# A change to a kernel

A Trainium2 kernel in raw Bass. Each change is traced through the code before it is run; then its result is given, and at the end why.

## The inputs

From the reference program:

~~~python
kernel_name = 'mk_cond_seq_d4_seqx_r4_a05c5b'
~~~

The reference program's inputs, by name, type and shape:

~~~text
x: float32 [4, 512, 512]
cond_2048: float32 [4, 512]
pos_BxS: int32 [4, 512]
mask_1x1xSxS_ff0: float32 [1, 1, 512, 512]
L0_cond_W_ada: float32 [1024, 512]
L0_cond_b_ada: float32 [1024]
L0_cond_Wq: float32 [512, 512]
L0_cond_Wkd: float32 [128, 512]
L0_cond_Wku: float32 [128, 128]
L0_cond_Wvu: float32 [128, 128]
L0_cond_Wo: float32 [512, 512]
L1_cond_ln1_w: float32 [512]
L1_cond_ln1_tw: float32 [512, 512]
L1_cond_ln2_w: float32 [512]
L1_cond_ln2_tw: float32 [512, 512]
L1_cond_Wq: float32 [512, 512]
L1_cond_Wk: float32 [64, 512]
L1_cond_Wv: float32 [64, 512]
L1_cond_Wo: float32 [512, 512]
L1_cond_Wg: float32 [2048, 512]
L1_cond_Wu: float32 [2048, 512]
L1_cond_Wd: float32 [512, 2048]
L2_cond_Wqkv: float32 [1536, 512]
L2_cond_q_bias: float32 [512]
L2_cond_v_bias: float32 [512]
L2_cond_scale_mul_log: float32 [1, 16, 1, 1]
L2_cond_Wproj: float32 [512, 512]
L2_cond_bproj: float32 [512]
L2_cond_Wada: float32 [3072, 512]
L2_cond_bada: float32 [3072]
L2_cond_Wfc1: float32 [2048, 512]
L2_cond_bfc1: float32 [2048]
L2_cond_Wfc2: float32 [512, 2048]
L2_cond_bfc2: float32 [512]
L3_cond_W1: float32 [8, 64, 256]
L3_cond_b1: float32 [8, 256]
L3_cond_W2: float32 [8, 256, 64]
L3_cond_b2: float32 [8, 64]
L3_cond_emb_W: float32 [512, 1024]
L3_cond_emb_b: float32 [1024]
L3_cond_ln_g: float32 [512]
L3_cond_ln_b: float32 [512]
L3_cond_out_W: float32 [512, 512]
L3_cond_out_b: float32 [512]
~~~

## The kernel

This version passes the check below. Parts that the changes do not touch are left out, as marked.

~~~python
from contextlib import ExitStack
import numpy as np
import concourse.bass as bass
from concourse import mybir
F32 = mybir.dt.float32
F32R = mybir.dt.float32r
I32 = mybir.dt.int32
ALU = mybir.AluOpType
ACT = mybir.ActivationFunctionType
AX_X = mybir.AxisListType.X
P = 128
B, T, D = 4, 512, 512
C = D // P
TT = T // P
# ... lines 15 to 19 left out
NAMES = ("pe", "act", "dve", "pool")
# ... lines 21 to 23 left out
    def act(self, k, e, b, at): pass
    def dve(self, k, e, b, at): pass
    def pool(self, k, e, b, at): pass
def start_wait(k, e, at, *names, but={}):
    for name in names:
        n = at[name] - but.get(name, 0)
        if n > 0:
            e.wait_ge(k.done[name], n)
class Norm(Step):
    def __init__(s, src, A, Bias, eps, rms=False, func=None, pair=None, extra=None, early=True):
        s.early = early
        s.src, s.A, s.Bias, s.eps, s.rms, s.pair, s.extra = src, A, Bias, eps, rms, pair, extra
        s.func = func or ACT.Identity
        s.m = 0 if rms else 1
        s.n = {"pe": 1 + s.m, "dve": s.m * C + 1 + C + (C if pair else 0),
               "act": C + 1 + s.m * C + (C if pair else 0) + (C if extra else 0)}
# ... lines 40 to 88 left out
        e.activation(k.sd, k.bank(1), ACT.Sqrt, bias=s.eps, scale=1.0)\
# ... lines 90 to 108 left out
    def __init__(s, groups, mats, put_act, put_dve, width=T, only=None, load=None, ready=None):
        s.groups, s.mats, s.put_act, s.put_dve = groups, mats, put_act, put_dve
        s.widths = width if isinstance(width, list) else [width] * groups
        s.only = only if isinstance(only, list) else [only] * groups
        s.load, s.ready = load, ready
        to_act = [s.by(g) == "act" for g in range(groups)]
        s.n = {"pe": groups, "act": sum(to_act), "dve": groups - sum(to_act)}
# ... lines 116 to 137 left out
    def act(s, k, e, b, at):
        if s.n["act"]:
            start_wait(k, e, at, "act", "dve", "pe", "pool")
        for g in range(s.groups):
            if s.by(g) == "act":
                e.wait_ge(k.done["pe"], at["pe"] + g + 1)
                s.put_act(e, b, g, k.bank(g % 4)[:, 0:s.widths[g]]).then_inc(k.done["act"], 1)
# ... lines 145 to 151 left out
def joined(*parts, only=None, load=None, ready=None):
    where = [(p, g) for p in parts for g in range(p.groups)]
# ... lines 154 to 162 left out
class Angles(Step):
    def __init__(s, beside):
        s.beside = beside
# ... lines 166 to 171 left out
    def dve(s, k, e, b, at):
        start_wait(k, e, {n: at[n] - s.beside.n.get(n, 0) for n in at}, "act", "dve", "pe", "pool")
        done = [0]
        def inc(ins):
            done[0] += 1
            ins.then_inc(k.done["dve"], 1)
            e.wait_ge(k.done["dve"], at["dve"] + done[0])
# ... lines 179 to 182 left out
        for src, parts, out in ((ang, (s.C1, s.C2, s.C3), k.sint), (r, (s.C1, s.C2), k.cost)):
            inc(e.tensor_scalar(kk, src, 1 / (2 * np.pi), s.MAGIC, ALU.mult, ALU.add))
            inc(e.tensor_scalar(kk, kk, s.MAGIC, None, ALU.subtract))
            for part in parts:
                inc(e.scalar_tensor_tensor(out=r, in0=kk, scalar=-part, in1=src, op0=ALU.mult, op1=ALU.add))
                src = r
# ... lines 189 to 192 left out
    def act(s, k, e, b, at):
        start_wait(k, e, at, "act", "dve", "pe", "pool")
        e.wait_ge(k.done["dve"], at["dve"] + s.n["dve"])
        e.activation(k.sinr[:], k.sint, ACT.Sin).then_inc(k.done["act"], 1)
        e.activation(k.cosr[:], k.cost, ACT.Sin).then_inc(k.done["act"], 1)
class Ordered(Step):
    def number(s, orders):
        s.orders = orders
        s.i = {op: (name, n + 1) for name, order in orders.items() for n, op in enumerate(order)}
        s.n = {name: len(order) for name, order in orders.items()}
# ... lines 203 to 253 stand in the diff
            if kind == "mult":
# ... lines 255 to 290 stand in the diff
        for kind, index in s.orders["pe"]:
            if kind == "sum":
                for c in range(C):
                    s.wait(k, e, at, "square", (index, c))
                    mm = e.matmul(k.bank(index), k.strip[:, 4 * (C - 1 - c):4 * (C - 1 - c) + P],
                                  (k.scratch, k.hN)[index][:, c, :], start=c == 0, stop=c == C - 1)
            else:
                w, c = index
                s.wait(k, e, at, "inverse", w)
                if w:
                    s.wait(k, e, at, "scale", (0, c))
                mm = e.matmul(k.bank(2 + c), k.sinr[:, c * P:(c + 1) * P], k.Pb[:, w, :], start=True, stop=True)
            mm.then_inc(k.done["pe"], 1)
    def act(s, k, e, b, at):
        start_wait(k, e, at, "act", "dve", "pe", "pool")
# ... lines 306 to 501 stand in the diff
        s.S = NCH * B
        s.ups = 2 if gated else 1
        pe, act, dve = [], [], []
        for p in range(len(pieces)):
            dve += [("high", p), ("low", p)]
        for st in range(s.S + 1):
            if st < s.S:
                pe += [("up", (st, t, w)) for t in range(2) for w in range(s.ups)]
                for t in range(2):
                    act.append(("act", (st, t)))
                    if gated:
                        dve.append(("gate", (st, t)))
                    act.append(("hidden high", (st, t)))
                    dve.append(("hidden low", (st, t)))
                j, b = divmod(st, B)
                if j + 1 < NCH and b in (1, 2):
                    for p in range(len(pieces)):
                        if b == 1 + p % 2:
                            dve += [("high", (j + 1) * len(pieces) + p), ("low", (j + 1) * len(pieces) + p)]
            if st >= 1:
                pe += [("down", (st - 1, m)) for m in range(C)]
                dve += [("add", (st - 1, m)) for m in range(C)]
        s.number({"pe": pe, "act": act, "dve": dve})
# ... lines 525 to 528 left out
    def pe(s, k, e, b, at):
        start_wait(k, e, at, "act", "dve", "pool")
        for kind, index in s.orders["pe"]:
            if kind == "up":
# ... lines 533 to 540 left out
                mats = [m for c in range(C) for m in
                        three(*[s.up(v, j % 2, c, w, t) for v in range(2)], k.HH(q, c), k.HL(q, c))]
                for i, (lhsT, rhs) in enumerate(mats):
                    mm = e.matmul(k.bank(s.ups * t + w), lhsT, rhs, start=i == 0, stop=i == len(mats) - 1)
                mm.then_inc(k.done["pe"], 1)
            else:
# ... lines 547 to 552 left out
                mats = [mt for t in range(2) for mt in
                        three(*[s.down(v, j % 2, t, m) for v in range(2)],
                              k.hidH[:, st % 2, t, :], k.hidL[:, st % 2, t, :])]
                for i, (lhsT, rhs) in enumerate(mats):
                    mm = e.matmul(k.bank(4 + m), lhsT, rhs, start=i == 0, stop=i == len(mats) - 1)
                mm.then_inc(k.done["pe"], 1)
    def act(s, k, e, b, at):
        start_wait(k, e, at, "act", "dve", "pe", "pool")
        for kind, (st, t) in s.orders["act"]:
            if kind == "act":
                s.wait(k, e, at, "up", (st, t, 0))
                if st >= 2:
                    s.wait(k, e, at, "hidden low", (st - 2, t))
                if s.gated:
                    if st >= 1:
                        s.wait(k, e, at, "gate", (st - 1, t))
                    ins = e.activation(k.t1[:, t, :], k.bank(2 * t), ACT.Silu)
                else:
                    ins = e.activation(k.hN[:, 2 * (st % 2) + t, :], k.bank(t), ACT.Gelu_apprx_tanh,
                                       bias=s.hbias[:, 2 * (st // B) + t:2 * (st // B) + t + 1], scale=1.0)
            else:
                s.wait(k, e, at, "gate" if s.gated else "act", (st, t))
                if st >= 2:
                    s.wait(k, e, at, "down", (st - 2, C - 1))
                ins = e.activation(k.hidH[:, st % 2, t, :], k.hN[:, 2 * (st % 2) + t, :], ACT.Copy)
            ins.then_inc(k.done["act"], 1)
    def dve(s, k, e, b, at):
        start_wait(k, e, at, "act", "dve", "pe", "pool")
        for kind, index in s.orders["dve"]:
# ... lines 582 to 588 left out
            elif kind == "low":
# ... lines 590 to 592 left out
                ins = e.tensor_tensor(k.Wsplit[1][:, j % 2, o:o + w], k.staged(index, w),
                                      k.Wsplit[0][:, j % 2, o:o + w].bitcast(F32), ALU.subtract)
            elif kind == "gate":
# ... lines 596 to 600 left out
                ins = e.tensor_tensor(k.hN[:, 2 * (st % 2) + t, :], k.t1[:, t, :], k.bank(2 * t + 1), ALU.mult)
            elif kind == "hidden low":
# ... lines 603 to 606 left out
                ins = e.tensor_tensor(k.hidL[:, st % 2, t, :], k.hN[:, 2 * (st % 2) + t, :],
                                      k.hidH[:, st % 2, t, :].bitcast(F32), ALU.subtract)
            else:
# ... lines 610 to 614 left out
                ins = e.scalar_tensor_tensor(out=k.xs(q, m), in0=k.bank(4 + m),
# ... lines 616 to 620 left out
def conditioned_stack(nc, a, out):
    ctx = ExitStack()
    with ctx:
        def sb(name, shape, dt=F32):
            return ctx.enter_context(nc.sbuf_tensor("sb_" + name, shape, dt))
# ... lines 626 to 629 left out
        k.bank = lambda i: psum[:, i, :]
        x = sb("x", [P, C, B, T])
        k.hN = sb("hN", [P, C, T])
        k.t1 = sb("t1", [P, C, T])
        k.Pb = sb("Pb", [P, 2, T])
        k.sd, k.rstd = k.Pb[:, 0, :], k.Pb[:, 1, :]
        k.cosr = sb("cos", [P, T])
        k.sinr = sb("sin", [P, T])
# ... lines 638 to 646 stand in the diff
        k.sums = sb("sums", [P, 64])
        k.rsum = sb("rsum", [P, 64])
        k.smul = sb("smul", [P, C])
# ... lines 650 to 656 left out
        comb = sb("comb", [P, 6, C, B])
        def over(scope, name, shape, dt=F32):
            return scope.enter_context(nc.sbuf_tensor("sb_" + name, shape, dt))
# ... lines 660 to 689 stand in the diff
        k.staged = lambda n, w: k.WM[:, n % 2, 0:w]
        k.cost, k.sint = k.scratch[:, 0, :], k.scratch[:, 1, :]
        vbias = k.cosr[:]
        k.pos = k.bias[:, :, :].bitcast(I32)
        k.ropet = k.scratch[:, :, :]
        k.done = {n: sem(n + "_done") for n in NAMES}
        l_x, l_const, l_cond = sem("l_x"), sem("l_const"), sem("l_cond")
        l_w = [sem(f"l_w{i}") for i in range(4)]
        l_down3 = sem("l_down3")
        l_bias = [sem(f"l_bias{i}") for i in range(2)]
# ... lines 700 to 704 left out
        one = lambda b: bass.ds(b, 1)
# ... lines 706 to 708 left out
        hN = lambda b, c: k.hN[:, c, :]
        R = lambda i, c: k.R[:, i, c, :]
        COLS = [("L1_cond_ln1_w", 4), ("L1_cond_ln2_w", 4), ("L2_cond_q_bias", 4), ("L2_cond_bproj", 4),
# ... lines 712 to 717 left out
        MODB = [("L0_cond_b_ada", 0, 8), ("L2_cond_bada", 16, 24), ("L3_cond_emb_b", 40, 8)]
        def view(w, base, width, n=C):
# ... lines 720 to 726 left out
        def rows(name):
            return a[name].rearrange("(c p) m -> p c m", p=P)
        def copies(dst, scale=lambda g: 1.0, bias=None):
# ... lines 730 to 737 left out
        def residual(bias=None, gamma=None):
# ... lines 739 to 750 left out
        class Ada(Ordered):
            def __init__(s):
                pe, act = [], [("silu", 0)]
                for j in range(ADA_BLOCKS + 1):
                    if j < ADA_BLOCKS:
                        pe.append(("block", j))
                        act.append(("row", j))
                    if j >= 1:
                        pe.append(("turn", j - 1))
                act.append(("scales", 0))
                s.number({"pe": pe, "act": act, "dve": [("eps", 0), ("eps", 1)]})
            def pe(s, k, e, b, at):
                e.wait_ge(l_cond, 16)
                for kind, j in s.orders["pe"]:
                    if kind == "block":
# ... lines 766 to 771 left out
                        for c in range(C):
                            mm = e.matmul(k.bank(1 + j % 2)[0:B, :], cond[:, int(j >= 4), c, :], w[:, c, :],
                                          start=c == 0, stop=c == C - 1)
                    else:
                        if j == 0:
                            e.wait_ge(l_const, 16 * n_const)
                        s.wait(k, e, at, "row", j)
                        for t in range(4):
                            mm = e.transpose(k.bank(0)[:, B * (4 * j + t):B * (4 * j + t + 1)],
                                             k.hN[0:B, j % C, t * P:(t + 1) * P], k.ident[0:B, 0:B])
                    mm.then_inc(k.done["pe"], 1)
            def act(s, k, e, b, at):
                e.wait_ge(l_cond, 16)
                for kind, j in s.orders["act"]:
                    if kind == "silu":
                        ins = e.activation(cond[:, 1, :, :], cond[:, 0, :, :], ACT.Silu)
                    elif kind == "row":
                        s.wait(k, e, at, "block", j)
                        if j >= C:
                            s.wait(k, e, at, "turn", j - C)
                        ins = e.activation(k.hN[0:B, j % C, :], k.bank(1 + j % 2)[0:B, :], ACT.Copy)
                    else:
                        e.wait_ge(l_const, 16 * n_const)
                        ins = e.activation(k.smul[:], k.smul[:], ACT.Exp)
                    ins.then_inc(k.done["act"], 1)
            def dve(s, k, e, b, at):
                e.memset(eps5[:], 1e-5).then_inc(k.done["dve"], 1)
# ... lines 799 to 805 stand in the diff
                    done[0] += 1
                    ins.then_inc(k.done["dve"], 1)
                    e.wait_ge(k.done["dve"], at["dve"] + done[0])
                def wide(ap):
# ... lines 810 to 816 stand in the diff
                    m = mod[:, t0:t0 + n, :]
                    inc(e.tensor_scalar(m, m, 1.0, None, ALU.add))
                inc(e.tensor_tensor(comb[:, 0], mod[:, 8:12, :], wide(col["L1_cond_ln1_w"]), ALU.mult))
                inc(e.tensor_tensor(comb[:, 1], mod[:, 12:16, :], wide(col["L1_cond_ln2_w"]), ALU.mult))
                inc(e.tensor_tensor(comb[:, 2], mod[:, 20:24, :], wide(col["L2_cond_bfc2"]), ALU.mult))
                inc(e.tensor_tensor(comb[:, 5], mod[:, 16:20, :], wide(col["L2_cond_bproj"]), ALU.mult))
                inc(e.tensor_tensor(comb[:, 3], mod[:, 40:44, :], wide(col["L3_cond_ln_g"]), ALU.mult))
# ... lines 824 to 836 stand in the diff
        inv_root = float(1 / np.sqrt(np.float32(32)))
        layer0 = [
            Norm(k.xs, modc(0), modc(4), eps5[:, 0:1]),
            joined(Linear(1, lambda b, g: [(wkd[:, c, :], hsrc(c)) for c in range(C)],
                          *copies(lambda b, g: latent)),
                   Linear(C, dense(wq0, hsrc), *copies(lambda b, g: R(0, g), lambda g: inv_root)),
# ... lines 843 to 850 stand in the diff
            Linear(TT, lambda b, g: [(k.hN[:, c, g * P:(g + 1) * P], wv1[:, c, :]) for c in range(C)],
                   *put_v(1), width=64),
            Linear(C, dense(wq1, hsrc), *copies(lambda b, g: R(0, g), lambda g: 0.125)),
            Linear(1, lambda b, g: [(wk1[:, c, :], hsrc(c)) for c in range(C)], *copies(lambda b, g: R(1, 0))),
            only="act", load=(l_w[1], 64), ready=("dve", 0))
        layer1a = [
# ... lines 857 to 864 stand in the diff
        def put_v2(e, b, g, bank):
            if b == 0 and g == 0:
                e.wait_ge(l_vb, 32)
            return e.tensor_tensor(v_at(2, g), bank, vbias, ALU.add)
        layer2a = [
            Norm(k.xs, modc(24), modc(32), eps6[:, 0:1], extra=combc(5)),
            joined(Linear(TT, lambda b, g: [(k.hN[:, c, g * P:(g + 1) * P], wqkv2[:, c, 2 * D:3 * D])
                                            for c in range(C)], None, put_v2),
                   Linear(C, dense(wqkv2, hsrc), *copies(lambda b, g: R(0, g),
# ... lines 874 to 881 stand in the diff
        gelu_bias = col["L3_cond_b1"]
        def gelu_put(e, b, g, bank):
# ... lines 884 to 894 left out
        for layer, loads in ((1, [2, 1] * NCH), (2, [2] * NCH)):
# ... lines 896 to 914 left out
        for stages, looped in phases:
            starts.append(dict(total))
            for n in NAMES:
                total[n] += (B if looped else 1) * sum(st.n.get(n, 0) for st in stages)
        starts.append(dict(total))
# ... lines 920 to 926 stand in the diff
                    e.wait_ge(k.done[name], starts[p][name])
        def engine(e, name, first, last):
            for (stages, looped), start in list(zip(phases, starts))[first:last]:
                if not any(st.n.get(name, 0) or st.n == {} for st in stages):
                    continue
                per = {n: sum(st.n.get(n, 0) for st in stages) for n in NAMES}
# ... lines 933 to 944 left out
        def _(e):
# ... lines 946 to 978 left out
            for j in range(NCH):
# ... lines 980 to 983 left out
                e.dma_start(k.WM[:, j % 2, 0:C * HC].rearrange("p (c m) -> p c m", c=C),
                            rows("L2_cond_Wfc1")[:, :, j * HC:(j + 1) * HC]).then_inc(l_m[j % 2], 16)
                e.dma_start(k.WM[:, j % 2, C * HC:C * HC + 2 * D].rearrange("p (t m) -> p t m", t=2),
                            rows("L2_cond_Wfc2")[:, 2 * j:2 * j + 2, :]).then_inc(l_m[j % 2], 16)
# ... lines 988 to 994 left out
            per = sum(st.n.get("dve", 0) for st in layer3)
            for b in range(B):
                e.wait_ge(k.done["dve"], starts[L3P]["dve"] + (b + 1) * per)
# ... lines 998 to 1000 left out
        def _(e):
            e.dma_start(k.ident[:], a["ident"]).then_inc(l_const, 16)
            e.dma_start(k.ones[:], a["ones"]).then_inc(l_const, 16)
            e.dma_start(k.strip[:], a["strip"]).then_inc(l_const, 16)
            e.dma_start(perm[:], a["perm"].rearrange("w p m -> p w m")).then_inc(l_const, 16)
# ... lines 1006 to 1015 stand in the diff
            e.memset(modb[:], 0.0).then_inc(s_zero, 1)
            e.wait_ge(s_zero, 1)
            for name, t0, n in MODB:
                e.dma_start(modb[:, t0:t0 + n], a[name]).then_inc(l_const, 16)
            e.dma_start(k.bias[:], a["mask0"].rearrange("(i p) t -> p i t", p=P)).then_inc(l_bias[0], 16)
            for dst, name in ((wq0, "L0_cond_Wq"), (wkd, "L0_cond_Wkd"), (wo0, "L0_cond_Wo")):
                e.dma_start(dst, rows(name)).then_inc(l_w[0], 16)
            e.dma_start(wku, a["L0_cond_Wku"]).then_inc(l_w[0], 16)
            e.dma_start(wvu, a["L0_cond_Wvu"]).then_inc(l_w[0], 16)
            for dst, name in ((wq1, "L1_cond_Wq"), (wk1, "L1_cond_Wk"), (wv1, "L1_cond_Wv"), (wo1, "L1_cond_Wo")):
                e.dma_start(dst, rows(name)).then_inc(l_w[1], 16)
# ... lines 1027 to 1032 left out
            e.dma_start(wqkv2, rows("L2_cond_Wqkv")).then_inc(l_w[2], 16)
            e.dma_start(wo2, rows("L2_cond_Wproj")).then_inc(l_w[2], 16)
            e.dma_start(k.bias[:], a["mask"].rearrange("(i p) t -> p i t", p=P)).then_inc(l_bias[1], 16)
            e.dma_start(vbias, a["L2_cond_v_bias"].rearrange("o d -> (o d)").partition_broadcast(P))\
                .then_inc(l_vb, 16)
            e.dma_start(k.sinr[:], a["spread"]).then_inc(l_vb, 16)
# ... lines 1039 to 1052 left out
        def _(e):
# ... lines 1054 to 1058 left out
        def _(e):
# ... lines 1060 to 1063 left out
        def _(e):
# ... lines 1065 to 1088 left out
def _constants():
    f = np.float32
    eye = np.eye(P, dtype=f)
# ... lines 1092 to 1099 left out
    f32 = (1.0 / f(10000.0) ** (np.arange(0, 32, 2, dtype=f) / f(32))).astype(f)
    ang = (np.arange(T, dtype=f)[None, :] * f32[row % 16][:, None]).astype(f)
    sgn = np.where(row % 32 < 16, -1, 1).astype(f)[:, None]
# ... lines 1103 to 1111 stand in the diff
    return {n: np.ascontiguousarray(v, dtype=f) for n, v in o.items()}
def kernel(**inputs):
    import concourse.bacc as _bacc
# ... lines 1115 to 1124 left out
~~~

## The check

Each version is built for the chip and then run in the instruction-level simulator with its race detector on. The run must end, and the outputs must be finite and agree with the reference within bounds. A version can fail by a data race, a semaphore race, a deadlock, NaN or inf, wrong values, a read of memory that it has not written, or a refusal by the build. The simulator fills memory that was never written with NaN and refuses most reads of bytes that still belong to an earlier tile.

## Change 1, to the kernel above

~~~diff
--- before.py
+++ after.py
@@ -203,51 +203,29 @@
     def wait(s, k, e, at, kind, index):
         name, n = s.i[(kind, index)]
         e.wait_ge(k.done[name], at[name] + n)
-class SplitTiles(Ordered):
-    def high(s, k, e, at, name):
-        src, high, _ = s.parts[name]
-        return e.activation(high, src, ACT.Copy)
-    def low(s, k, e, at, name):
-        src, high, low = s.parts[name]
-        s.wait(k, e, at, "high", name)
-        return e.tensor_tensor(low, src, high.bitcast(F32), ALU.subtract)
-class Rope(SplitTiles):
-    def __init__(s, tiles, values, perm, cos, sin):
-        s.perm, s.cos, s.sin = perm, cos, sin
-        s.parts = {g: tile for g, tile in enumerate(tiles)}
-        s.parts.update({("v", j): tile for j, tile in enumerate(values)})
+class Rope(Ordered):
+    def __init__(s, tiles, perm, cos, sin):
+        s.perm, s.cos, s.sin, s.tiles = perm, cos, sin, tiles
         n = s.count = len(tiles)
-        act, dve = [("high", ("v", j)) for j in range(len(values))], []
-        for g in range(n + 2):
+        dve = []
+        for g in range(n + 1):
             if g < n:
                 dve.append(("mult", g))
-            if g < len(values):
-                dve.append(("low", ("v", g)))
-            if 1 <= g <= n:
+            if g >= 1:
                 dve.append(("add", g - 1))
-                act.append(("high", g - 1))
-            if g >= 2:
-                dve.append(("low", g - 2))
-        s.number({"pe": [("perm", g) for g in range(n)], "pool": [("cos", g) for g in range(n)],
-                  "act": act, "dve": dve})
+        s.number({"pe": [("perm", g) for g in range(n)], "pool": [("cos", g) for g in range(n)], "dve": dve})
     def pe(s, k, e, b, at):
         start_wait(k, e, at, "act", "dve", "pool")
         for g in range(s.count):
             if g >= 4:
                 s.wait(k, e, at, "mult", g - 4)
-            e.matmul(k.bank(g % 4), s.perm, s.parts[g][0], start=True, stop=True).then_inc(k.done["pe"], 1)
+            e.matmul(k.bank(g % 4), s.perm, s.tiles[g], start=True, stop=True).then_inc(k.done["pe"], 1)
     def pool(s, k, e, b, at):
         start_wait(k, e, at, "act", "dve", "pe", "pool")
         for g in range(s.count):
-            z = s.parts[g][0]
+            z = s.tiles[g]
             s.wait(k, e, at, "perm", g)
             e.tensor_tensor(z, z, s.cos, ALU.mult).then_inc(k.done["pool"], 1)
-    def act(s, k, e, b, at):
-        start_wait(k, e, at, "act", "dve", "pe", "pool")
-        for _, name in s.orders["act"]:
-            if name in range(s.count):
-                s.wait(k, e, at, "add", name)
-            s.high(k, e, at, name).then_inc(k.done["act"], 1)
     def dve(s, k, e, b, at):
         start_wait(k, e, at, "act", "dve", "pe", "pool")
         for kind, g in s.orders["dve"]:
@@ -255,36 +233,23 @@
                 s.wait(k, e, at, "perm", g)
                 if g >= 4:
                     s.wait(k, e, at, "add", g - 4)
-                ins = e.tensor_tensor(k.ropet[:, g % 4, :], k.bank(g % 4), s.sin, ALU.mult)
-            elif kind == "add":
+                e.tensor_tensor(k.ropet[:, g % 4, :], k.bank(g % 4), s.sin, ALU.mult).then_inc(k.done["dve"], 1)
+            else:
                 s.wait(k, e, at, "mult", g)
                 s.wait(k, e, at, "cos", g)
-                z = s.parts[g][0]
-                ins = e.tensor_tensor(z, z, k.ropet[:, g % 4, :], ALU.add)
-            else:
-                ins = s.low(k, e, at, g)
-            ins.then_inc(k.done["dve"], 1)
-class QKNorm(SplitTiles):
-    def __init__(s, tiles, values):
-        s.parts = {divmod(g, C): tile for g, tile in enumerate(tiles)}
-        s.parts.update({("v", j): tile for j, tile in enumerate(values)})
-        pe, act, dve = [], [], [("low", ("v", j)) for j in range(TT)]
+                z = s.tiles[g]
+                e.tensor_tensor(z, z, k.ropet[:, g % 4, :], ALU.add).then_inc(k.done["dve"], 1)
+class QKNorm(Ordered):
+    def __init__(s):
+        pe, act, dve = [], [], []
         for w in range(2):
             act += [("square", (w, c)) for c in range(C)]
-            if w == 0:
-                act += [("high", ("v", j)) for j in range(TT)]
             act.append(("root", w))
-            pe += [("sum", w)]
+            pe.append(("sum", w))
             dve += [("guard", w), ("inverse", w)]
         for w in range(2):
             pe += [("spread", (w, c)) for c in range(C)]
-            act += [("high", (w, c)) for c in range(C)]
-            for c in range(C):
-                dve.append(("scale", (w, c)))
-                if c or w:
-                    dve.append(("low", (w, c - 1) if c else (0, C - 1)))
-        dve.append(("low", (1, C - 1)))
-        s.scaled = [(w, c) for w in range(2) for c in range(C)]
+            dve += [("scale", (w, c)) for c in range(C)]
         s.number({"pe": pe, "act": act, "dve": dve})
     def pe(s, k, e, b, at):
         start_wait(k, e, at, "act", "dve", "pool")
@@ -306,196 +271,162 @@
         for kind, index in s.orders["act"]:
             if kind == "square":
                 w, c = index
-                ins = e.activation((k.scratch, k.hN)[w][:, c, :], k.R[:, w, c, :], ACT.Square)
-            elif kind == "high":
-                if index in s.scaled:
-                    s.wait(k, e, at, "scale", index)
-                ins = s.high(k, e, at, index)
+                e.activation((k.scratch, k.hN)[w][:, c, :], k.R[:, w, c, :], ACT.Square)\
+                    .then_inc(k.done["act"], 1)
             else:
                 s.wait(k, e, at, "sum", index)
-                ins = e.activation(k.Pb[:, index, :], k.bank(index), ACT.Sqrt)
-            ins.then_inc(k.done["act"], 1)
+                e.activation(k.Pb[:, index, :], k.bank(index), ACT.Sqrt).then_inc(k.done["act"], 1)
     def dve(s, k, e, b, at):
         start_wait(k, e, at, "act", "dve", "pe", "pool")
         for kind, index in s.orders["dve"]:
             if kind == "guard":
                 s.wait(k, e, at, "root", index)
-                ins = e.tensor_scalar(k.Pb[:, index, :], k.Pb[:, index, :], 1e-12, None, ALU.max)
+                e.tensor_scalar(k.Pb[:, index, :], k.Pb[:, index, :], 1e-12, None, ALU.max)\
+                    .then_inc(k.done["dve"], 1)
             elif kind == "inverse":
                 s.wait(k, e, at, "guard", index)
-                ins = e.reciprocal(k.Pb[:, index, :], k.Pb[:, index, :])
-            elif kind == "low":
-                ins = s.low(k, e, at, index)
+                e.reciprocal(k.Pb[:, index, :], k.Pb[:, index, :]).then_inc(k.done["dve"], 1)
             else:
                 w, c = index
                 s.wait(k, e, at, "spread", index)
                 z = k.R[:, w, c, :]
-                ins = e.scalar_tensor_tensor(out=z, in0=z, scalar=1.0 if w else k.smul[:, c:c + 1],
-                                             in1=k.bank(2 + c), op0=ALU.mult, op1=ALU.mult)
-            ins.then_inc(k.done["dve"], 1)
+                e.scalar_tensor_tensor(out=z, in0=z, scalar=1.0 if w else k.smul[:, c:c + 1],
+                                       in1=k.bank(2 + c), op0=ALU.mult, op1=ALU.mult)\
+                    .then_inc(k.done["dve"], 1)
 def three(wh, wl, xh, xl):
     return [(wh, xh), (wh, xl), (wl, xh)]
 class Attention(Ordered):
-    PARTS = 3
-    def __init__(s, H, khead, vhead, bias_loaded, tiles_of, V, Vz):
-        s.V, s.Vz = V, Vz
-        s.H, s.khead, s.vhead, s.bias_loaded, s.tiles_of = H, khead, vhead, bias_loaded, tiles_of
+    def __init__(s, H, ktile, vhead, bias_loaded, tiles_of):
+        s.H, s.ktile, s.vhead, s.bias_loaded, s.tiles_of = H, ktile, vhead, bias_loaded, tiles_of
         s.biased = bias_loaded is not None
         s.dv = D // H
         s.per = H // C
         s.U = TT * H
-        pe, act, dve = [], [], []
-        pool = [("pad q", (0, p)) for p in range(2)]
-        for h in range(H):
-            pool += [("pad q", (h + 1, p)) for p in range(2) if h + 1 < H]
-            pool += [("pad v", (h, p)) for p in range(2)]
-        last = s.U - 1
-        for t in range(s.U + 12):
-            if t == 0:
-                pe.append(("scores", 0))
-            if t < last:
-                pe.append(("scores", t + 1))
-            if t - 1 in range(s.U):
-                dve.append(("recip", t - 1))
-            if t <= last:
-                dve.append(("max", t))
-                act.append(("exp", t))
-            if t - 2 in range(s.U):
-                dve.append(("low", t - 2))
-            if t - 1 in range(s.U):
-                dve.append(("high", t - 1))
-            if t - 2 in range(s.U):
-                pe.append(("turn high", t - 2))
-                act.append(("copy high", t - 2))
-            if t - 3 in range(s.U):
-                pe.append(("turn low", t - 3))
-                act.append(("copy low", t - 3))
-            h, part = divmod(t - 7, TT)
-            if h in range(H) and part < s.PARTS:
-                pe.append(("values", (h, part)))
-                if h % s.per == s.per - 1 and part == s.PARTS - 1:
-                    act.append(("outcopy", h // s.per))
-        s.number({"pe": pe, "act": act, "dve": dve, "pool": pool})
+        s.each = TT * s.per
+        pairs, each = s.U // 2, s.each // 2
+        pe, act, dve = [("scores", 0), ("scores", 1)], [], []
+        for p in range(pairs + 2 * each):
+            if p + 1 < pairs:
+                pe += [("scores", 2 * p + 2), ("scores", 2 * p + 3)]
+            if p < pairs:
+                dve += [("max", 2 * p), ("max", 2 * p + 1)]
+                act += [("exp", 2 * p), ("exp", 2 * p + 1)]
+            if p - 1 in range(pairs):
+                pe += [("turn", 2 * p - 2), ("turn", 2 * p - 1)]
+                act.append(("copy", 2 * p - 2))
+                dve.append(("copy", 2 * p - 1))
+            c, late = divmod(p - each - 2, each)
+            if c in range(C):
+                if late == 0:
+                    dve.append(("recip", c))
+                if late < TT:
+                    pe.append(("values", (c, late)))
+                if late == TT - 1:
+                    pe.append(("spread", c))
+                    act.append(("out", c))
+                    dve.append(("divide", c))
+        s.number({"pe": pe, "act": act, "dve": dve})
+    def where(s, u):
+        ci, hl = divmod(u, s.per)
+        return (*divmod(ci, TT), hl)
     def S(s, k, u):
-        return k.bank((0, 1, 7)[u % 3])
+        return k.bank(u % 4)
     def width(s, u):
-        return P * s.tiles_of(u % TT)
-    def turned(s, k, u, p):
-        return k.bank(2 + 2 * (u % 2) + p)[:, 0:s.width(u)]
-    def pool(s, k, e, b, at):
-        start_wait(k, e, at, "act", "dve", "pe", "pool")
-        for kind, (h, p) in s.orders["pool"]:
-            if kind == "pad q":
-                if h >= 2:
-                    s.wait(k, e, at, "scores", (h - 2) * TT + TT - 1)
-                ins = e.tensor_tensor(k.Qz[p][:, h % 2, :], k.Q[p][:, h // s.per, :].bitcast(F32),
-                                      k.heads[s.per][:, h % s.per:h % s.per + 1].to_broadcast([P, T]), ALU.mult)
-            else:
-                if h >= 2:
-                    s.wait(k, e, at, "values", (h - 2, s.PARTS - 1))
-                v = s.V[p][:, :, s.vhead(h) * s.dv:(s.vhead(h) + 1) * s.dv].bitcast(F32)
-                shape = [P, TT, s.per, s.dv]
-                ins = e.tensor_tensor(s.Vz[p][:, h % 2].rearrange("p j (a d) -> p j a d", a=s.per),
-                                      v.unsqueeze(2).to_broadcast(shape),
-                                      k.places[s.per][:, h % s.per].unsqueeze(1).unsqueeze(3).to_broadcast(shape),
-                                      ALU.mult)
-            ins.then_inc(k.done["pool"], 1)
+        return P * s.tiles_of(s.where(u)[1])
+    def copied(s, k, e, at, u):
+        s.wait(k, e, at, "copy", u)
     def pe(s, k, e, b, at):
         start_wait(k, e, at, "act", "dve", "pool")
         for kind, u in s.orders["pe"]:
-            if kind != "values":
-                h, i = divmod(u, TT)
-                n = s.tiles_of(i)
             if kind == "scores":
-                s.wait(k, e, at, "pad q", (h, 1))
-                if u >= 3:
-                    s.wait(k, e, at, "max" if s.biased else "exp", u - 3)
-                w = P * max(n, 2)
-                mats = three(*[k.Qz[p][:, h % 2, i * P:(i + 1) * P] for p in range(2)],
-                             *[k.K[p][:, s.khead(h), 0:w] for p in range(2)])
-                for m, (lhsT, rhs) in enumerate(mats):
-                    mm = e.matmul(s.S(k, u)[:, 0:w], lhsT, rhs, start=m == 0, stop=m == 2)
-            elif kind.startswith("turn"):
-                p = int(kind == "turn low")
-                s.wait(k, e, at, ("high", "low")[p], u)
+                c, i, hl = s.where(u)
+                if u >= 4:
+                    s.wait(k, e, at, "max" if s.biased else "exp", u - 4)
+                rows = slice(hl * s.dv, (hl + 1) * s.dv)
+                mm = e.matmul(s.S(k, u)[:, 0:s.width(u)], k.R[rows, 0, c, i * P:(i + 1) * P],
+                              k.R[rows, 1, s.ktile(c), 0:s.width(u)], start=True, stop=True)
+            elif kind == "turn":
+                s.wait(k, e, at, "exp", u)
                 if u >= 2:
-                    s.wait(k, e, at, ("copy high", "copy low")[p], u - 2)
-                for j in range(n):
-                    mm = e.transpose(s.turned(k, u, p)[:, j * P:(j + 1) * P].bitcast(F32R),
-                                     k.Pr[p][:, u % 2, j * P:(j + 1) * P], k.identr[:])
+                    s.wait(k, e, at, "copy", u - 2)
+                for j in range(s.tiles_of(s.where(u)[1])):
+                    mm = e.transpose(k.bank(4 + u % 2)[:, j * P:(j + 1) * P],
+                                     k.hN[:, u % C, j * P:(j + 1) * P], k.ident[:])
+            elif kind == "values":
+                c, j = u
+                if j == 0:
+                    for last in (s.each * (c + 1) - 2, s.each * (c + 1) - 1):
+                        s.wait(k, e, at, "copy", last)
+                    if c:
+                        s.wait(k, e, at, "out", c - 1)
+                first = min(q for q in range(TT) if s.tiles_of(q) > j) * P
+                for hl in range(s.per):
+                    rows, v = slice(hl * s.dv, (hl + 1) * s.dv), s.vhead(c, hl) * s.dv
+                    mm = e.matmul(k.bank(6)[rows, first:T], k.V[:, j, v:v + s.dv],
+                                  k.PT[:, c % 2, hl, j, first:T], start=j == 0, stop=j == TT - 1)
             else:
-                h, part = u
-                if part == 0:
-                    s.wait(k, e, at, "pad v", (h, 1))
-                    s.wait(k, e, at, "copy low", h * TT + TT - 1)
-                    if h % s.per == 0 and h >= s.per:
-                        s.wait(k, e, at, "outcopy", h // s.per - 1)
-                mats = []
-                for j in range(TT):
-                    first = min(q for q in range(TT) if s.tiles_of(q) > j) * P
-                    mats += [(v, pt, first) for v, pt in
-                             three(*[s.Vz[p][:, h % 2, j, :] for p in range(2)],
-                                   *[k.PT[p][:, h % 2, j, first:T] for p in range(2)])]
-                each = len(mats) // s.PARTS
-                for m in range(part * each, (part + 1) * each):
-                    lhsT, rhs, first = mats[m]
-                    mm = e.matmul(k.bank(6)[:, first:T], lhsT, rhs,
-                                  start=h % s.per == 0 and m == 0,
-                                  stop=h % s.per == s.per - 1 and m == len(mats) - 1)
+                s.wait(k, e, at, "recip", u)
+                if u:
+                    s.wait(k, e, at, "divide", u - 1)
+                for i in range(TT):
+                    o = u * s.each + i * s.per
+                    rs = k.rsum[:, o:o + s.per].unsqueeze(2).to_broadcast([P, s.per, s.dv])
+                    mm = e.matmul(k.bank(7)[:, i * P:(i + 1) * P], rs, k.ident[:], start=True, stop=True)
             mm.then_inc(k.done["pe"], 1)
+    def copy_waits(s, k, e, at, u):
+        s.wait(k, e, at, "turn", u)
+        c, _, _ = s.where(u)
+        if c >= 2:
+            s.wait(k, e, at, "values", (c - 2, TT - 1))
+    def turned(s, k, u):
+        c, i, hl = s.where(u)
+        return (k.PT[:, c % 2, hl, 0:s.tiles_of(i), i * P:(i + 1) * P],
+                k.bank(4 + u % 2)[:, 0:s.width(u)].rearrange("p (j q) -> p j q", q=P))
     def dve(s, k, e, b, at):
         start_wait(k, e, at, "act", "dve", "pe", "pool")
         for kind, u in s.orders["dve"]:
-            src = k.hN[:, u % C, 0:s.width(u)]
-            high = k.Pr[0][:, u % 2, 0:s.width(u)]
-            rsum = k.rsum[:, u:u + 1]
             if kind == "max":
                 s.wait(k, e, at, "scores", u)
                 if s.biased:
                     if u >= C:
-                        s.wait(k, e, at, "low", u - C)
+                        s.wait(k, e, at, "turn", u - C)
                     e.wait_ge(s.bias_loaded, 16)
-                    ins = e.tensor_tensor_reduce(src, s.S(k, u)[:, 0:s.width(u)], k.bias[:, u % TT, 0:s.width(u)],
+                    ins = e.tensor_tensor_reduce(k.hN[:, u % C, 0:s.width(u)], s.S(k, u)[:, 0:s.width(u)],
+                                                 k.bias[:, s.where(u)[1], 0:s.width(u)],
                                                  -1.0, 3.0e38, ALU.add, ALU.min, k.nmax[:, u:u + 1])
                 else:
                     ins = e.tensor_reduce(k.nmax[:, u:u + 1], s.S(k, u)[:, 0:s.width(u)], AX_X, ALU.max, negate=True)
+            elif kind == "copy":
+                s.copy_waits(k, e, at, u)
+                ins = e.tensor_copy(*s.turned(k, u))
             elif kind == "recip":
-                s.wait(k, e, at, "exp", u)
-                ins = e.reciprocal(rsum, k.sums[:, u:u + 1])
-            elif kind == "high":
-                s.wait(k, e, at, "recip", u)
-                if u >= 2:
-                    s.wait(k, e, at, "turn high", u - 2)
-                ins = e.tensor_scalar(high, src, rsum, None, ALU.mult)
+                s.wait(k, e, at, "exp", s.each * (u + 1) - 1)
+                ins = e.reciprocal(k.rsum[:, u * s.each:(u + 1) * s.each], k.sums[:, u * s.each:(u + 1) * s.each])
             else:
-                s.wait(k, e, at, "high", u)
-                if u >= 2:
-                    s.wait(k, e, at, "turn low", u - 2)
-                ins = e.scalar_tensor_tensor(out=k.Pr[1][:, u % 2, 0:s.width(u)], in0=src, scalar=rsum,
-                                             in1=high.bitcast(F32), op0=ALU.mult, op1=ALU.subtract)
+                s.wait(k, e, at, "out", u)
+                s.wait(k, e, at, "spread", u)
+                ins = e.tensor_tensor(k.t1[:, u, :], k.t1[:, u, :], k.bank(7), ALU.mult)
             ins.then_inc(k.done["dve"], 1)
     def act(s, k, e, b, at):
         start_wait(k, e, at, "act", "dve", "pe", "pool")
         for kind, u in s.orders["act"]:
-            h, i = divmod(u, TT)
             if kind == "exp":
                 s.wait(k, e, at, "max", u)
                 dst = k.hN[:, u % C, 0:s.width(u)]
                 if not s.biased and u >= C:
-                    s.wait(k, e, at, "low", u - C)
-                ins = e.activation(dst, dst if s.biased else s.S(k, u)[:, 0:s.width(u)], ACT.Exp, bias=k.nmax[:, u:u + 1],
-                                   scale=-1.0 if s.biased else 1.0, accum_out=k.sums[:, u:u + 1])
-            elif kind.startswith("copy"):
-                p = int(kind == "copy low")
-                s.wait(k, e, at, ("turn high", "turn low")[p], u)
-                if h >= 2:
-                    s.wait(k, e, at, "values", (h - 2, s.PARTS - 1))
-                ins = e.activation(k.PT[p][:, h % 2, 0:s.tiles_of(i), i * P:(i + 1) * P],
-                                   s.turned(k, u, p).rearrange("p (j q) -> p j q", q=P), ACT.Copy)
+                    s.wait(k, e, at, "turn", u - C)
+                ins = e.activation(dst, dst if s.biased else s.S(k, u)[:, 0:s.width(u)], ACT.Exp,
+                                   bias=k.nmax[:, u:u + 1], scale=-1.0 if s.biased else 1.0,
+                                   accum_out=k.sums[:, u:u + 1])
+            elif kind == "copy":
+                s.copy_waits(k, e, at, u)
+                ins = e.activation(*s.turned(k, u), ACT.Copy)
             else:
-                s.wait(k, e, at, "values", ((u + 1) * s.per - 1, s.PARTS - 1))
+                s.wait(k, e, at, "values", (u, TT - 1))
                 ins = e.activation(k.t1[:, u, :], k.bank(6), ACT.Copy)
             ins.then_inc(k.done["act"], 1)
+def three(wh, wl, xh, xl):
+    return [(wh, xh), (wh, xl), (wl, xh)]
 class Mlp(Ordered):
     def __init__(s, gated, pieces, loaded, hbias=None, gamma=None):
         s.gated, s.pieces, s.loaded, s.hbias, s.gamma = gated, pieces, loaded, hbias, gamma
@@ -638,9 +569,6 @@
         k.ident = sb("ident", [P, P])
         k.ones = sb("ones", [P, P])
         perm = sb("perm", [P, 2, P])
-        k.heads = {2: sb("heads2", [P, 2])[:], 4: sb("heads4", [P, 4])[:]}
-        k.places = {n: sb(f"places{n}", [P, n, n])[:] for n in (2, 4)}
-        k.identr = sb("identr", [P, P], F32R)
         k.strip = sb("strip", [P, P + 4 * (C - 1)])
         k.freq = sb("freq", [P, 1])
         k.nmax = sb("nmax", [P, 64])
@@ -660,30 +588,19 @@
         with ExitStack() as inner:
             hide = over(inner, "experts", [P, ET, T])
         with ExitStack() as attention_scope:
-            with ExitStack() as inner:
-                k.Pr = [over(inner, f"Pr{i}", [P, 2, T], F32R) for i in range(2)]
-                k.Qz = [over(inner, f"Qz{i}", [P, 2, T], F32R) for i in range(2)]
             k.R = over(attention_scope, "R", [P, 2, C, T])
-            k.V = [over(attention_scope, f"V{i}", [P, TT, D], F32R) for i in range(2)]
-            k.Q = [over(attention_scope, f"Q{i}", [P, C, T], F32R) for i in range(2)]
-            k.K = [over(attention_scope, f"K{i}", [P, C, T], F32R) for i in range(2)]
-            with ExitStack() as inner:
-                over(inner, "W_used", [P, 8192])
-                Vz2 = [over(inner, f"Vz{i}", [P, 2, TT, P], F32R) for i in range(2)]
+            k.V = over(attention_scope, "V", [P, TT, D])
             W = over(attention_scope, "W", [P, 10240])
             k.bias = over(attention_scope, "bias", [P, TT, T])
             with ExitStack() as inner:
                 k.scratch = over(inner, "scratch", [P, 4, T])
-            k.PT = [over(attention_scope, f"PT{i}", [P, 2, TT, T], F32R) for i in range(2)]
+            k.PT = over(attention_scope, "PT", [P, 2, 4, TT, T])
         with ExitStack() as scope:
             Hs = [over(scope, f"H{i}", [P, C, B, T], F32R) for i in range(2)]
             k.Wsplit = [over(scope, f"Ws{i}", [P, 2, 3072], F32R) for i in range(2)]
             k.hidH = over(scope, "hidH", [P, 2, 2, T], F32R)
             k.hidL = over(scope, "hidL", [P, 2, 2, T], F32R)
             k.WM = over(scope, "WM", [P, 2, 2048])
-        Vflat = [v[:].rearrange("p j d -> p (j d)") for v in k.V]
-        narrow = [v[:, 0:TT * P].rearrange("p (j d) -> p j d", j=TT) for v in Vflat]
-        Vz = [v[:, TT * P:3 * TT * P].rearrange("p (s j d) -> p s j d", s=2, j=TT) for v in Vflat]
         W0, W1 = W[:, 0:8192], W[:, 5248:10240]
         k.HH = lambda b, c: Hs[0][:, c, b, :]
         k.HL = lambda b, c: Hs[1][:, c, b, :]
@@ -799,7 +716,7 @@
                 e.memset(eps6[:], 1e-6).then_inc(k.done["dve"], 1)
         ada = Ada()
         class Mods(Step):
-            n = {"dve": 14}
+            n = {"dve": 13}
             def dve(s, k, e, b, at):
                 done = [0]
                 def inc(ins):
@@ -810,7 +727,6 @@
                     return ap.unsqueeze(2).to_broadcast([P, C, B])
                 start_wait(k, e, at, "pe", "dve", "act")
                 e.wait_ge(l_const, 16 * n_const)
-                inc(e.tensor_copy(k.identr[:], k.ident[:]))
                 inc(e.tensor_copy(mod[:].rearrange("p t b -> p (t b)"), k.bank(0)[:, 0:ADA * B]))
                 inc(e.tensor_tensor(mod[:], mod[:], modb[:].unsqueeze(2).to_broadcast([P, ADA, B]), ALU.add))
                 for t0, n in ((0, 4), (8, 8), (24, 8), (40, 4)):
@@ -824,13 +740,9 @@
                 inc(e.tensor_tensor(comb[:, 4], mod[:, 40:44, :], wide(col["L3_cond_ln_b"]), ALU.mult))
                 inc(e.tensor_tensor(comb[:, 4], comb[:, 4], mod[:, 44:48, :], ALU.add))
                 assert done[0] == s.n["dve"], done
-        split_q = [(R(0, c), k.Q[0][:, c], k.Q[1][:, c]) for c in range(C)]
-        split_k = [(R(1, c), k.K[0][:, c], k.K[1][:, c]) for c in range(C)]
+        tiles_q, tiles_k = [R(0, c) for c in range(C)], [R(1, c) for c in range(C)]
         def v_at(layer, j):
-            return {0: k.t1[:, 1, j * P:(j + 1) * P], 1: k.R[:, 1, 1, j * 64:(j + 1) * 64], 2: k.t1[:, j, :]}[layer]
-        def split_v(layer):
-            V, width = ((narrow, P), (narrow, 64), (k.V, D))[layer]
-            return [(v_at(layer, j), V[0][:, j, 0:width], V[1][:, j, 0:width]) for j in range(TT)]
+            return k.V[:, j, 0:(P, 64, D)[layer]]
         put_v = lambda layer: copies(lambda b, g: v_at(layer, g))
         all_tiles = lambda i: TT
         latent = k.t1[:, 0, :]
@@ -843,8 +755,8 @@
                    load=(l_w[0], 80), ready=("act", 0)),
             joined(Linear(TT, lambda b, g: [(latent[:, g * P:(g + 1) * P], wvu)], *put_v(0), width=P),
                    Linear(C, lambda b, g: [(wku[:, g * P:(g + 1) * P], latent)], *copies(lambda b, g: R(1, g)))),
-            Rope(split_q + split_k, split_v(0), perm[:, 0, :], k.cosr[:], k.sinr[:]),
-            Attention(16, lambda h: h // 4, lambda h: h // 4, l_bias[0], lambda i: i + 1, narrow, Vz),
+            Rope(tiles_q + tiles_k, perm[:, 0, :], k.cosr[:], k.sinr[:]),
+            Attention(16, lambda c: c, lambda c, hl: c, l_bias[0], lambda i: i + 1),
             Linear(C, dense(wo0, asrc), *residual(), only="dve"),
         ]
         projections1 = joined(
@@ -857,8 +769,8 @@
             Norm(k.xs, combc(0), None, eps6[:, 0:1], rms=True),
             projections1,
             Angles(beside=projections1),
-            Rope(split_q + split_k[:1], split_v(1), perm[:, 1, :], k.cosr[:], k.sinr[:]),
-            Attention(8, lambda h: 0, lambda h: 0, None, all_tiles, narrow, Vz),
+            Rope(tiles_q + tiles_k[:1], perm[:, 1, :], k.cosr[:], k.sinr[:]),
+            Attention(8, lambda c: 0, lambda c, hl: 0, None, all_tiles),
             Linear(C, dense(wo1, asrc), *residual(), only="dve"),
         ]
         norm1b = [Norm(k.xs, combc(1), None, eps6[:, 0:1], rms=True, pair=(k.HH, k.HL))]
@@ -874,8 +786,8 @@
                                                          bias=lambda g: col["L2_cond_q_bias"][:, g:g + 1])),
                    Linear(C, lambda b, g: dense(wqkv2, hsrc)(b, g + C), *copies(lambda b, g: R(1, g))),
                    only=["dve"] * TT + ["act"] * 2 * C, load=(l_w[2], 32), ready=("act", C)),
-            QKNorm(split_q + split_k, split_v(2)),
-            Attention(16, lambda h: h // 4, lambda h: h, l_bias[1], all_tiles, k.V, Vz2),
+            QKNorm(),
+            Attention(16, lambda c: c, lambda c, hl: 4 * c + hl, l_bias[1], all_tiles),
             Linear(C, dense(wo2, asrc), *residual(gamma=modc(16)), only="dve"),
         ]
         norm2b = [Norm(k.xs, modc(28), modc(36), eps6[:, 0:1], pair=(k.HH, k.HL), extra=combc(2))]
@@ -920,7 +832,7 @@
         L1P, M1P, L2P, M2P, L3P = 2, 4, 5, 7, 8
         PICK = {"pe": lambda st: st.pe, "act": lambda st: st.act, "dve": lambda st: st.dve,
                 "pool": lambda st: st.pool}
-        n_const = 11 + len(COLS) + len(MODB) + 1
+        n_const = 7 + len(COLS) + len(MODB) + 1
         def wait_all(e, p):
             for name in NAMES:
                 if starts[p][name]:
@@ -1006,10 +918,6 @@
             e.dma_start(k.cosr[:], a["cos0"]).then_inc(l_const, 16)
             e.dma_start(k.sinr[:], a["sin0"]).then_inc(l_const, 16)
             e.dma_start(k.freq[:], a["freq"]).then_inc(l_const, 16)
-            e.dma_start(k.heads[2], a["heads2"]).then_inc(l_const, 16)
-            e.dma_start(k.heads[4], a["heads4"]).then_inc(l_const, 16)
-            for n in (2, 4):
-                e.dma_start(k.places[n], a[f"places{n}"]).then_inc(l_const, 16)
             for name, _ in COLS:
                 e.dma_start(col[name], a[name]).then_inc(l_const, 16)
             e.dma_start(k.smul[:], a["L2_cond_scale_mul_log"]).then_inc(l_const, 16)
@@ -1103,9 +1011,6 @@
     o["cos0"], o["sin0"] = np.cos(ang), np.sin(ang) * sgn
     f64 = (1.0 / f(10000.0) ** (np.arange(0, 64, 2, dtype=f) / f(64))).astype(f)
     o["freq"] = (f64[row % 32] * np.where(row % 64 < 32, -1, 1))[:, None]
-    o["heads2"], o["heads4"] = np.kron(np.eye(2), np.ones((64, 1))), np.kron(np.eye(4), np.ones((32, 1)))
-    for n in (2, 4):
-        o[f"places{n}"] = np.broadcast_to(np.eye(n), (P, n, n))
     i = np.arange(T)
     hidden = (np.abs(i[None] - i[:, None]) > 64) & ~(i % 64 == 0)[None] | (i[None] // P > i[:, None] // P)
     o["mask0"] = np.where(hidden, f(-1e30), f(0))
~~~

### Trace

1. The hunks in order.
   - SplitTiles goes. Rope loses its act ops and its value tiles, and keeps pe banks 0-3, pool `cos`, and dve `mult`/`add` on `k.ropet`.
   - QKNorm loses every high/low op.
   - Attention is rewritten: S banks `u % 4`, turn banks 4/5, values bank 6, row-sum spread bank 7. It has one F32 `k.PT`, uses `k.R` directly, and puts no ops on pool.
   - `three` is defined a second time.
   - `heads`, `places` and `identr` go. V, Q, K, Pr, Qz and Vz shrink to one V, and PT becomes `[P, 2, 4, TT, T]`.
   - Mods n goes 14 to 13.
   - `v_at` points to `k.V`, and call sites and `n_const` (11 to 7) follow. The four DMAs and their constants go.

2. Counts. Mods: copy, add, 4 scalar adds, then comb 0, 1, 2, 5, 3, 4, 4 gives 2+4+7 = 13, so the assert holds. Constant DMAs: ident, ones, strip, perm, cos0, sin0, freq = 7. COLS, MODB and smul follow, matching `7 + len(COLS) + len(MODB) + 1`.

3. Space per partition. Attention scope: R 16 KiB, V 8, W 40, bias 8, PT 2*4*4*512*4 = 64; total 136. It was 16+16+16+16+40+8+32 = 144. The Mlp scope is 64+48+8+8+16 = 144, unchanged. The peak does not grow.

4. Moved addresses. W is now at 24-64 KiB (was 64-104), bias at 64-72, and scratch/PT start at 72. Does W now collide with Hs (0-64) where it formerly met Wsplit? Norm1b writes HH after wo1 matmuls read W. Its output depends on its own pe sum matmul, queued behind those reads. The Trainium skill's PSUM page says matmuls start and complete in program order, so the W reads are over. Layer 2 loads formerly overwrote Wsplit, which M1's last `down` reads. That is later than any `up` read of H, so a wait that was safe there covers Hs too. WM (128-144) met PT before and meets PT's 128-136 now. The wait lines are left out, as are the layer 3 weight views and ET of `hide`; `hide` at base 0 would meet W only beyond 24 KiB. No printed line shows that.

5. Rope. `mult` g waits perm g and add g-4; `cos` g waits perm g before overwriting z; `add` waits mult and cos. PE g=4 waits mult 0 before reusing bank 0. Last add g=7 is issued at loop g=8. `s.n` has no act, and the default step plus `st.n.get` cover that. All eight tiles are closed.

6. QKNorm. `root` waits sum, `guard` root, `inverse` guard, `spread` inverse. The second w waits `scale (0, c)` before bank 2+c is rewritten. Removed high/low waits guarded only removed buffers. Attention reads R after start_wait on dve.

7. Attention indices. H=16: per 4, each 16, U 64; u = 16c + 4i + hl, and `where` returns (c, i, hl). `o = u*each + i*per` selects the same columns of sums/rsum, 64 wide. H=8: per 2, each 8, U 32. Query rows hl*32 (or hl*64) match key rows in both operands, as tile positions 0/32/64/96 require. Layer 0 V column is c*32, layer 1 is 0, layer 2 is (4c+hl)*32 = h*32, the same heads as before.

8. Schedule, H=8 (each halved to 4, pairs 16). p=0: scores 0-3, max 0/1, exp 0/1. p=1: scores 4/5 wait exp 0/1; turns 0/1; copy 0 act, copy 1 dve. Values (0,0) come at p=6 and (0,3) with spread 0 at p=9. Copy 16 is also at p=9 and waits values (0,3): can that cycle? PE at p=9 issues turn 16, turn 17, then values (0,3). Turn 17 waits copy 15, from p=8 on dve, and turn 16 waits copy 14. Neither needs copy 16, so it resolves. Last chunk: c=3 values at p=18..21, under 24. For H=16 (halved each 8) last is p=34..37, under 48.

9. Other cycles. Values (1,0) at p=10 waits out 0, queued on act at p=9 behind copy 16, which waits values (0,3); that is earlier on PE. Spread 1 waits divide 0, also p=9. Exp 4 (unbiased) or max 4 (biased) waits turn 0, issued on PE at p=1 after scores 4; turn 0 waits only exp 0. No loop.

10. Hazards. S bank reuse at u+4 waits the sole or last reader: max when biased, exp when not. hN slot u%4 waits turn u-4. Turn bank waits copy u-2. PT half c%2 waits values (c-2, 3). Values (c,0) waits the last two copies, one act and one dve; each queue is strict FIFO per the Trainium skill, so earlier copies are done. Bank 6 waits out c-1; bank 7 waits divide c-1.

11. Is anything unwritten read in layer 0? Copy i writes j in 0..i at columns i*128. Values j reads columns j*128 to 512, so q >= j, all written. j=0 covers the full width with start.

12. Start flags in bank 6. Heads interleave under each j with start at j=0. They write disjoint quadrants, 32 partitions each (64 for H=8). The Trainium skill's PSUM page says groups in different quadrants are independent. Column tiles may share a bank at once. Row-tiled scores of neighbouring u go to different banks, and reuse at u+4 keeps the same hl.

13. Spread. lhsT is rsum broadcast to `[P, per, dv]`, 128 columns; with ident, out[m, q] = rsum[q, head(m)]. That matches t1's layout of head rows by query columns. Each i restarts on separate columns; start clears bits, not data. Divide reads t1 after out, and only bank 7 from PSUM, so one PSUM input.

14. V and types. `k.V` is written by Linear before pe start_wait. Layer 1 uses 64 of 512 columns. All operands are F32; transposes write fp32 to fp32 PSUM with F32 ident. Pool no longer has attention ops, and no wait names `pad q` or `pad v`. The duplicate `three` is identical.

15. Weighing. The riskiest new access is the copy into PT half c%2, closed by `s.wait(k, e, at, "values", (c - 2, TT - 1))`. The remaining doubt is the shifted W against unprinted layer 3 placement. No printed line leads to a fault, and full fp32 should not lose accuracy. The forecast is a pass.

Verdict before the run: it passes the check (chance of passing: 82 in 100).

### Result

The version was refused by the build.

~~~text
AssertionError: matmul: the stationary operand (lhsT) lowers to [[64, 128], [1, 4], [0, 32]], which must be a [K, M] pattern with exactly one free dimension (got 3 dims including the partition dim); slice or rearrange lhsT so its free dims merge (the compiler back end: "RHS AP can only have one free dimension")
  line 965, in _: engine(e, "pe", 1, len(phases))
  line 852, in engine: body(b)
  line 848, in body: PICK[name](st)(k, e, b, at)
  line 374, in pe: mm = e.matmul(k.bank(7)[:, i * P:(i + 1) * P], rs, k.ident[:], start=True, stop=True)
~~~

## Trying a fix

The build refuses the row-sum spread of `Attention.pe`. Its `lhsT` is `rs`, a slice of `k.rsum` with `unsqueeze(2)` and a broadcast to `[P, s.per, s.dv]`. In the message, `[64, 128]` is the 64-column row over 128 partitions, `[1, 4]` walks the 4 heads of a 16-head layer, and `[0, 32]` repeats each value 32 times. Steps 1 and 0 cannot merge, so two free dims remain where one is allowed. The added line `rs = ...` set it off. A repair has to give each matmul one head: column `o + hl` repeated `s.dv` times, into rows `hl * s.dv` onward of bank 7. That needs no expanded buffer or extra count. The other printed stationary slices in the rewritten `Attention`, of `k.R`, `k.hN` and `k.V`, have one free dim.

~~~diff
--- before.py
+++ after.py
@@ -371,6 +371,8 @@
                 for i in range(TT):
                     o = u * s.each + i * s.per
-                    rs = k.rsum[:, o:o + s.per].unsqueeze(2).to_broadcast([P, s.per, s.dv])
-                    mm = e.matmul(k.bank(7)[:, i * P:(i + 1) * P], rs, k.ident[:], start=True, stop=True)
+                    for hl in range(s.per):
+                        rs = k.rsum[:, o + hl:o + hl + 1].to_broadcast([P, s.dv])
+                        mm = e.matmul(k.bank(7)[hl * s.dv:(hl + 1) * s.dv, i * P:(i + 1) * P], rs, k.ident[:],
+                                      start=True, stop=True)
             mm.then_inc(k.done["pe"], 1)
     def copy_waits(s, k, e, at, u):
~~~

Each `lhsT` now lowers to the partition dim and one step-0 dim, and the four or two outputs fill the same 128 rows of bank 7. Each output covers whole quadrants, and a later `start` clears bits, not data. The single increment stays on the last matmul, so no count moves. The remaining risks are a refusal of a step-0 stationary operand and a second fault in code the build had not reached. Both look smaller than the chance of a pass. Chance of passing: 83 in 100.

The patched version read memory that it had not written, or went out of bounds.

~~~text
RuntimeError: Attempt to read data for sbuf tensor sb_W (id: 31) accessed memory that's potentially conflicting with
  - sb_experts (line 589, 
~~~

### A second try, on top of the first

The first fault is gone: the build accepts the spread, and a fault that it hid shows. The message, cut after `line 589`, says a read of `sb_W` met bytes in conflict with `sb_experts`, the buffer `hide` with `ET` rows from the scope's base. Before the change R 16, V 16, V's second part aside, Q 16 and K 16 KiB put `W` at 64-104. With one V and no Q or K it starts at 24 and ends at 64. Likely layer 3 fills `hide` while weights in `W` are still needed. Step 4 named this doubt but excused it. The shrunk allocations set it off. A repair has to return `W`, `bias` and `scratch` to 64, 104 and 112 KiB within 144. PT's 64 KiB then fits as two 32 KiB halves, one below `W` and one above `bias`.

~~~diff
--- before.py
+++ after.py
@@ -364,5 +364,5 @@
                     rows, v = slice(hl * s.dv, (hl + 1) * s.dv), s.vhead(c, hl) * s.dv
                     mm = e.matmul(k.bank(6)[rows, first:T], k.V[:, j, v:v + s.dv],
-                                  k.PT[:, c % 2, hl, j, first:T], start=j == 0, stop=j == TT - 1)
+                                  k.PT[c % 2][:, hl, j, first:T], start=j == 0, stop=j == TT - 1)
             else:
                 s.wait(k, e, at, "recip", u)
@@ -383,5 +383,5 @@
     def turned(s, k, u):
         c, i, hl = s.where(u)
-        return (k.PT[:, c % 2, hl, 0:s.tiles_of(i), i * P:(i + 1) * P],
+        return (k.PT[c % 2][:, hl, 0:s.tiles_of(i), i * P:(i + 1) * P],
                 k.bank(4 + u % 2)[:, 0:s.width(u)].rearrange("p (j q) -> p j q", q=P))
     def dve(s, k, e, b, at):
@@ -593,9 +593,11 @@
             k.R = over(attention_scope, "R", [P, 2, C, T])
             k.V = over(attention_scope, "V", [P, TT, D])
+            k.PT = [over(attention_scope, "PT0", [P, 4, TT, T])]
+            over(attention_scope, "gap", [P, 2048])
             W = over(attention_scope, "W", [P, 10240])
             k.bias = over(attention_scope, "bias", [P, TT, T])
             with ExitStack() as inner:
                 k.scratch = over(inner, "scratch", [P, 4, T])
-            k.PT = over(attention_scope, "PT", [P, 2, 4, TT, T])
+            k.PT.append(over(attention_scope, "PT1", [P, 4, TT, T]))
         with ExitStack() as scope:
             Hs = [over(scope, f"H{i}", [P, C, B, T], F32R) for i in range(2)]
~~~

R, V, the first half and the gap take 16+8+32+8 = 64 KiB, so `W`, `bias` and `scratch` regain their earlier addresses and the second half ends at 144, the old total. `hide` then meets `W` no more than in the passing kernel. The halves keep their indices and waits, and lie where Q, K and the old PT lay. The left-out load waits near `WM`, and layer 3 code not yet reached, are the remaining risk, which looks small. Chance of passing: 88 in 100.

The patched version passed the check.

The run confirms the two patches together, not on a chip; the gap and the split of `k.PT` were not tested apart. Together they cure both faults for the check and keep the change. The 8 KiB gap is given up. "has to return" claims too much: the message asks only that `W` clear `hide`, and `bias` placed before `W` would lift it to 32 KiB, enough for that if `ET` is at most 16. That layer 3 fills `hide` while weights in `W` are still needed was guessed at left-out lines. "V's second part aside" is false: V's 16 KiB held both parts. "where Q, K and the old PT lay" omits V's second part, at 24-32.

## Why change 1 failed

Two rules decide the case. A stationary operand must be a [K, M] pattern with exactly one free dimension, which the build's message states. The earlier kernel had no such spread: it scaled each row by `rsum` on dve, in the "high" and "low" ops, so no broadcast view reached a matmul as `lhsT`.

The second rule is that tensors of sibling scopes share bytes, so a tensor's start and size decide which of the others may be live with it. V's second part, Q and K had held `W` at 64 KiB, away from `hide`; nothing else in the printed lines keeps the two apart.

On a chip. The build refuses this version, so no program exists and nothing reaches a chip.

The trace in hindsight. Step 13 failed. It wrote that "lhsT is rsum broadcast to `[P, per, dv]`, 128 columns", and then, of this operand, checked only the algebra and the t1 layout. It assumed that `per` times `dv` columns are as good as one run of 128.

Step 14 repeated the miss by checking the operands' dtype and not their shape.

Step 4 had the second fault in hand: it placed `hide` at base 0 and `W` from 24 KiB, and left the meeting open because `ET` and the layer 3 views are not printed. The second run shows that the two do conflict. The totals of step 3 (136, 144) and the trips of step 8 hold, but a total that does not grow says nothing about which tensors meet.

Step 15 named the PT copy as the riskiest access and concluded that "No printed line leads to a fault", which is false of the printed line `rs = ...` that the build refused. The patched version leaves the waits around that copy as they were and passes.

To carry over. When a change feeds a broadcast view to a matmul as `lhsT`, write its access pattern as [step, count] pairs and check that the free dimensions merge into one. A correct element count and correct algebra do not show that. When a change shrinks tensors in an overlaid scope, list the new start of every tensor behind them and what each now shares bytes with; an equal or smaller total does not show that.
